# A change to a kernel

A Trainium2 kernel in Tile for eight cores. Each change is traced through the code before it is run; then its result is given, and at the end why.

## The inputs

From the reference program:

~~~python
kernel_name = 'mk_seq_postln_d1_jaxref_r8_65a276'
~~~

The reference program's inputs, by name, type and shape, before any split over the cores:

~~~text
L0_attn_hidden: bfloat16 [8, 256, 128]
L0_attn_W_in: bfloat16 [128, 1028]
L0_attn_dt_bias: bfloat16 [4]
L0_attn_A_log: bfloat16 [4]
L0_attn_norm_weight: bfloat16 [256]
L0_attn_W_out: bfloat16 [256, 128]
L0_ffn_shared_w1: bfloat16 [128, 512]
L0_ffn_shared_b1: bfloat16 [512]
L0_ffn_shared_w2: bfloat16 [512, 128]
L0_ffn_shared_b2: bfloat16 [128]
L0_ffn_router_w: bfloat16 [128, 8]
L0_ffn_router_b: bfloat16 [8]
L0_ffn_exp_w1: bfloat16 [8, 128, 512]
L0_ffn_exp_b1: bfloat16 [8, 512]
L0_ffn_exp_w2: bfloat16 [8, 512, 128]
L0_ffn_exp_b2: bfloat16 [8, 128]
~~~

## The kernel

This version passes the check below.

~~~python
import ml_dtypes
import numpy as np
from concourse import mybir
BF = mybir.dt.bfloat16
F32 = mybir.dt.float32
I32 = mybir.dt.int32
ACT = mybir.ActivationFunctionType
ALU = mybir.AluOpType
ENG = mybir.EngineType
PI = float(np.pi)
def input_shard_spec():
    return {"L0_attn_hidden": (("core_a", "core_b", "hbm"), None, None)}
def kernel(tc, ins, outs):
    nc = tc.nc
    out = outs[0]
    g = lambda n: ins[n]
    hid, W_in = g("L0_attn_hidden"), g("L0_attn_W_in")
    PE, ACTE, DVE, POOL, SP = nc.tensor, nc.scalar, nc.vector, nc.gpsimd, nc.sync
    u = np.arange(128)
    tri_np = (u[:, None] <= u[None, :]).astype(np.float32)
    mask_np = np.where(u[None, :] < u[:, None], -1e30, 0.0)
    hsel_np = (u[:, None] // 32 == np.arange(4)[None, :]).astype(np.float32)
    cb_np = np.concatenate([tri_np, np.ones((128, 128)), mask_np, hsel_np], axis=1)
    invf = (1.0 / 10000.0 ** (np.arange(32, dtype=np.float32) / 32)) / (2 * np.pi)
    cf_np = np.tile(invf, 4)[:, None].astype(np.float32).view(ml_dtypes.bfloat16)
    cb_d = nc.inline_tensor(np.concatenate([cb_np.astype(ml_dtypes.bfloat16), cf_np], axis=1), name="cb_const")
    with (
        tc.sbuf_pool(name="w", bufs=1) as wp,
        tc.sbuf_pool(name="a", bufs=1) as ap,
        tc.sbuf_pool(name="hs", bufs=4) as hsp,
        tc.psum_pool(name="ps", bufs=1) as ps,
        tc.manual_schedule(engines={ENG.Activation, ENG.DVE, ENG.PE, ENG.Pool, ENG.SP}),
    ):
        TT, TS, STT = DVE.tensor_tensor, DVE.tensor_scalar, DVE.scalar_tensor_tensor
        act, mm = ACTE.activation, PE.matmul
        def T(shape, dt, name):
            return ap.tile(shape, dt, name=name)
        def W(shape, name):
            return wp.tile(shape, BF, name=name)
        def P(shape, dt, name, tag):
            return ps.tile(shape, dt, name=name, tag=tag)
        x = W([128, 2, 128], "x")
        SP.dma_start(out=x[:], in_=hid[0].rearrange("(c p) d -> p c d", p=128))
        cb = W([128, 390], "cb")
        ACTE.dma_start(out=cb[:], in_=cb_d[:, :])
        win = W([128, 516], "win")
        win2 = W([128, 512], "win2")
        SP.dma_start(out=win[:], in_=W_in[:, 512:1028])
        SP.dma_start(out=win2[:], in_=W_in[:, 0:512])
        ACTE.preload_act_table_set("natural_log_exp_and_others")
        identb = W([128, 128], "identb")
        POOL.memset(identb[:], 1.0)
        POOL.affine_select(out=identb[:], in_=identb[:], pattern=[[-1, 128]], compare_op=ALU.is_equal, fill=0.0, base=0, channel_multiplier=1)
        dtb = W([1, 4], "dtb")
        POOL.dma_start(out=dtb[:], in_=g("L0_attn_dt_bias")[None, :])
        alog = W([128, 4], "alog")
        POOL.dma_start(out=alog[:], in_=g("L0_attn_A_log")[None, :].to_broadcast([128, 4]))
        consts = {}
        for nm, v in (("mhalf", -0.5), ("halfpi", PI / 2), ("eps6", 1e-6), ("eps5", 1e-5)):
            t = wp.tile([128, 1], F32, name=nm)
            POOL.memset(t[:], v)
            consts[nm] = t
        mhalf, halfpi, eps6, eps5 = (consts[k] for k in ("mhalf", "halfpi", "eps6", "eps5"))
        w1t = [W([128, 1, 512], "w1s"), W([128, 4, 512], "w1a"), W([128, 4, 512], "w1b")]
        wr = [W([128, 1, 512], "wrs"), W([128, 4, 512], "wra"), W([128, 4, 512], "wrb")]
        srcs = [g("L0_ffn_shared_w1")[None, :, :], g("L0_ffn_exp_w1")[0:4], g("L0_ffn_exp_w1")[4:8]]
        bsrc = [g("L0_ffn_shared_b1")[None, :], g("L0_ffn_exp_b1")[0:4], g("L0_ffn_exp_b1")[4:8]]
        w2t = [W([128, 1, 4, 128], "w2s"), W([128, 4, 4, 128], "w2a"), W([128, 4, 4, 128], "w2b")]
        w2src = [g("L0_ffn_shared_w2")[None, :, :], g("L0_ffn_exp_w2")[0:4], g("L0_ffn_exp_w2")[4:8]]
        wout = W([128, 2, 128], "wout")
        nw = W([128, 2], "nw")
        rwp = W([128, 8], "rwp")
        rwr = W([128, 8], "rwr")
        b2 = W([9, 128], "b2")
        def load_w1(k):
            n = srcs[k].shape[0]
            SP.dma_start(out=w1t[k][0:127], in_=srcs[k][:, 0:127, :].rearrange("e d f -> d e f"))
            SP.dma_start(out=wr[k][:], in_=srcs[k][:, 127, :][None, :, :].to_broadcast([128, n, 512]))
            SP.dma_start(out=w1t[k][127:128], in_=bsrc[k][None, :, :])
        load_w1(0)
        load_w1(1)
        SP.dma_start(out=wout[:], in_=g("L0_attn_W_out").rearrange("(c p) d -> p c d", p=128))
        SP.dma_start(out=nw[:], in_=g("L0_attn_norm_weight").rearrange("(c p) -> p c", p=128))
        SP.dma_start(out=rwp[0:127, :], in_=g("L0_ffn_router_w")[0:127, :])
        SP.dma_start(out=rwr[:], in_=g("L0_ffn_router_w")[127:128, :].to_broadcast([128, 8]))
        SP.dma_start(out=rwp[127:128, :], in_=g("L0_ffn_router_b")[None, :])
        SP.dma_start(out=w2t[0][:], in_=w2src[0].rearrange("e (p j) d -> p e j d", j=4))
        load_w1(2)
        for k in (1, 2):
            SP.dma_start(out=w2t[k][:], in_=w2src[k].rearrange("e (p j) d -> p e j d", j=4))
        SP.dma_start(out=b2[0:8, :], in_=g("L0_ffn_exp_b2")[:, :])
        SP.dma_start(out=b2[8:9, :], in_=g("L0_ffn_shared_b2")[None, :])
        def w1v(e):
            return w1t[0][:, 0, :] if e == 0 else w1t[1 + (e - 1) // 4][:, (e - 1) % 4, :]
        def w2v(e):
            return w2t[0][:, 0] if e == 0 else w2t[1 + (e - 1) // 4][:, (e - 1) % 4]
        def fold(e):
            k, i = (0, 0) if e == 0 else (1 + (e - 1) // 4, (e - 1) % 4)
            POOL.tensor_tensor(out=w1t[k][0:127, i, :], in0=w1t[k][0:127, i, :], in1=wr[k][0:127, i, :], op=ALU.subtract)
        tri256, trib = cb[:, 0:256], cb[:, 0:128]
        onesb, maskb, hsel = cb[:, 128:256], cb[:, 256:384], cb[:, 384:388]
        cf = cb[:, 388:390].bitcast(F32)
        ones_row = W([1, 128], "ones_row")
        DVE.memset(ones_row[:], 1.0)
        xT = T([128, 258], BF, "xT")
        DVE.memset(xT[:, 256:258], 0.0)
        x1T = [T([128, 128], BF, f"x1T_{c}") for c in range(2)]
        for c in range(2):
            DVE.memset(x1T[c][96:128, :], 1.0)
        xt_ps = P([128, 256], BF, "xt_ps", "b0")
        for c in range(2):
            PE.transpose(xt_ps[:, c * 128:(c + 1) * 128], x[:, c, :], identb[:])
        DVE.tensor_copy(out=xT[:, 0:256], in_=xt_ps[:])
        dt_ps = P([128, 2, 2, 4], F32, "dt_ps", "b1")
        for sh in range(2):
            for c in range(2):
                mm(dt_ps[:, sh, c, :], lhsT=xT[:, sh + c * 128: sh + c * 128 + 128], rhs=win[:, 512:516],
                   start=(sh == 0 and c == 0), stop=False, skip_group_check=True)
        mm(dt_ps[:], lhsT=ones_row[:], rhs=dtb[0:1, None, None, :].to_broadcast([1, 2, 2, 4]), start=False, stop=True, skip_group_check=True)
        pb = P([128, 2, 256], F32, "pb", "b3")
        pc = P([128, 2, 256], F32, "pc", "b4")
        px = P([128, 2, 256], F32, "px", "b5")
        pz = P([128, 2, 256], F32, "pz", "b6")
        for eo in range(2):
            mm(pb[:, eo, :], lhsT=win[:, eo:256:2], rhs=xT[:, 0:256], start=True, stop=True)
        for eo in range(2):
            mm(pc[:, eo, :], lhsT=win[:, 256 + eo:512:2], rhs=xT[:, 0:256], start=True, stop=True)
        for c in range(2):
            mm(pz[:, c, :], lhsT=win2[:, c * 128:(c + 1) * 128], rhs=xT[:, 0:256], start=True, stop=True)
        vm = T([128, 2, 2, 4], F32, "vm")
        TS(out=vm[:], in0=dt_ps[:], scalar1=40.0, scalar2=None, op0=ALU.min)
        ee = T([128, 2, 2, 4], F32, "ee")
        act(ee[:], vm[:], ACT.Exp)
        ll = T([128, 2, 2, 4], F32, "ll")
        act(ll[:], ee[:], ACT.Ln, bias=1.0)
        eA = T([128, 4], F32, "eA")
        act(eA[:], alog[:], ACT.Exp)
        ACTE.preload_act_table_set("silu_and_others")
        dth = T([128, 2, 4], BF, "dth")
        TT(out=dth[:], in0=dt_ps[:, 0], in1=ll[:, 0], op=ALU.max)
        dt = T([128, 2, 2, 4], F32, "dt")
        TT(out=dt[:], in0=dt_ps[:], in1=ll[:], op=ALU.max)
        dtl = T([128, 2, 4], BF, "dtl")
        TT(out=dtl[:], in0=dt[:, 0], in1=dth[:], op=ALU.subtract)
        eAb = eA[:, None, :].to_broadcast([128, 2, 4])
        dta = T([128, 2, 4], BF, "dta")
        STT(out=dta[:], in0=dt[:, 0], scalar=-1.0, in1=eAb, op0=ALU.mult, op1=ALU.mult)
        ndta = T([128, 2, 4], BF, "ndta")
        TT(out=ndta[:], in0=dt[:, 0], in1=eAb, op=ALU.mult)
        cum = [P([128, 128], F32, f"cum{c}", ["b2", "b0"][c]) for c in range(2)]
        for c in range(2):
            steps = [(t, b) for t in (dth, dtl) for b in range(c + 1)]
            for n, (t, b) in enumerate(steps):
                for h in range(4):
                    mm(cum[c][32 * h:32 * h + 32, :], lhsT=t[:, b, h:h + 1].to_broadcast([128, 32]), rhs=(trib if b == c else onesb),
                       start=(n == 0), stop=(n == len(steps) - 1), skip_group_check=True, tile_position=(0, 32 * h))
        bc = T([128, 2, 4, 128], BF, "bc")
        DVE.tensor_copy(out=bc[:, 0, 0:2, :], in_=pb[:, :, 0:128])
        act(bc[:, 0, 2:4, :], pc[:, :, 0:128], ACT.Copy)
        sz = T([128, 2, 256], BF, "sz")
        act(sz[:], pz[:], ACT.Silu)
        sn = [T([128, 128], BF, f"sn{c}") for c in range(2)]
        cs = [T([128, 128], BF, f"cs{c}") for c in range(2)]
        S2PI = 2 * PI * (1 - 2.0 ** -22)
        for c in range(2):
            ki = T([128, 128], I32, f"ki{c}")
            TS(out=ki[:], in0=cum[c][:], scalar1=cf, scalar2=None, op0=ALU.mult)
            fr = T([128, 128], F32, f"fr{c}")
            STT(out=fr[:], in0=cum[c][:], scalar=cf, in1=ki[:], op0=ALU.mult, op1=ALU.subtract)
            fa = T([128, 128], F32, f"fa{c}")
            STT(out=fa[:], in0=fr[:], scalar=-1.0, in1=fr[:], op0=ALU.mult, op1=ALU.max)
            act(sn[c][:], fr[:], ACT.Sin, scale=S2PI)
            act(cs[c][:], fa[:], ACT.Sin, scale=-S2PI, bias=halfpi[:, 0:1])
        ACTE.preload_act_table_set("natural_log_exp_and_others")
        for c in range(2):
            mm(px[:, c, :], lhsT=xT[:, c * 128:(c + 1) * 128], rhs=win2[:, 256:512], start=True, stop=True)
        D = T([128, 3, 4, 128], BF, "D")
        q_ps = P([128, 2, 4], F32, "q_ps", "b2")
        prod = T([128, 2, 2, 128], BF, "prod")
        def decay(k, tag):
            sb, tb = ((0, 0), (0, 1), (1, 1))[k]
            da = P([128, 4, 128], F32, f"da{k}", tag)
            steps = [(trib, ndta[:, sb, :, None].to_broadcast([128, 4, 128]))]
            if sb == tb:
                steps.append((identb[:], maskb[:, None, :].to_broadcast([128, 4, 128])))
            else:
                steps.append((onesb, dta[:, sb, :, None].to_broadcast([128, 4, 128])))
            for n, (l, r) in enumerate(steps):
                mm(da[:], lhsT=l, rhs=r, start=(n == 0), stop=False, skip_group_check=True)
            for h in range(4):
                mm(da[:, h, :], lhsT=dta[:, tb, h:h + 1].to_broadcast([128, 128]), rhs=trib, start=False, stop=(h == 3), skip_group_check=True)
            return da
        def rope_products(c):
            p1 = T([128, 4, 128], BF, f"p1_{c}")
            p2 = T([128, 4, 128], BF, f"p2_{c}")
            TT(out=p2[:], in0=bc[:, c], in1=sn[c][:, None, :].to_broadcast([128, 4, 128]), op=ALU.mult)
            TT(out=p1[:], in0=bc[:, c], in1=cs[c][:, None, :].to_broadcast([128, 4, 128]), op=ALU.mult)
            return p1, p2
        er = T([128, 2, 2, 128], BF, "er")
        orr = T([128, 2, 2, 128], BF, "orr")
        def rope_sums(c, p1, p2):
            TT(out=er[:, c], in0=p1[:, 0::2, :], in1=p2[:, 1::2, :], op=ALU.subtract)
            TT(out=orr[:, c], in0=p2[:, 0::2, :], in1=p1[:, 1::2, :], op=ALU.add)
        def qprod(c):
            POOL.tensor_tensor(out=prod[:, c], in0=bc[:, c, 0:2, :], in1=bc[:, c, 2:4, :], op=ALU.mult)
            for eo in range(2):
                mm(q_ps[:, c, :], lhsT=prod[:, c, eo, :], rhs=hsel, start=(c == 0 and eo == 0), stop=(eo == 1), skip_group_check=True)
        whh = T([128, 2, 4], F32, "whh")
        gq = T([128, 2, 4], F32, "gq")
        xw = T([128, 2, 4, 64], BF, "xw")
        xg = T([128, 2, 4, 64], BF, "xg")
        def weigh(c, dst, wt):
            TT(out=dst[:, c], in0=px[:, c, :].rearrange("p (h q) -> p h q", h=4), in1=wt[:, c, :, None].to_broadcast([128, 4, 64]), op=ALU.mult)
        def gqc(c):
            STT(out=gq[:, c, :], in0=q_ps[:, c, :], scalar=-0.5, in1=dt[:, 1, c, :], op0=ALU.mult, op1=ALU.mult)
        da0 = decay(0, "b7")
        qprod(0)
        POOL.tensor_tensor(out=whh[:], in0=dt[:, 0], in1=dt[:, 1], op=ALU.add)
        POOL.tensor_scalar(out=whh[:], in0=whh[:], scalar1=0.5, scalar2=None, op0=ALU.mult)
        da1 = decay(1, "b0")
        pA = rope_products(0)
        act(D[:, 0], da0[:], ACT.Exp)
        act(bc[:, 1, 0:2, :], pb[:, :, 128:256], ACT.Copy)
        act(bc[:, 1, 2:4, :], pc[:, :, 128:256], ACT.Copy)
        rope_sums(0, *pA)
        gqc(0)
        M = T([128, 3, 4, 128], BF, "M")
        s = [P([128, 3, 128], F32, f"s{h}", ["b3", "b4", "b6", "b1"][h]) for h in range(4)]
        def scores(sb, t0, t1, col):
            for k, t in enumerate((er, orr)):
                for h in range(4):
                    rs = slice(32 * h, 32 * h + 32)
                    mm(s[h][:, col:col + t1 - t0, :], lhsT=t[rs, sb, 0, :], rhs=t[rs, t0:t1, 1, :], start=(k == 0), stop=(k == 1), skip_group_check=True, tile_position=(32 * h, 0))
        fold(0)
        scores(0, 0, 1, 0)
        weigh(0, xw, whh)
        weigh(0, xg, gq)
        pB = rope_products(1)
        yT = [P([128, 2, 128], F32, f"yT{c}", ["b7", "b5"][c]) for c in range(2)]
        def y_first(c):
            for pr in range(2):
                mm(yT[c][:, pr, :], lhsT=xg[:, c, 2 * pr:2 * pr + 2, :], rhs=identb[:], start=(pr == 0), stop=False, skip_group_check=True)
        def y_add(c, blk, sb, h, stop):
            po = slice(64 * (h % 2), 64 * (h % 2) + 64)
            mm(yT[c][po, h // 2, :], lhsT=xw[:, sb, h, :], rhs=M[:, blk, h, :], start=False, stop=stop, skip_group_check=True)
        qprod(1)
        y_first(0)
        for h in range(4):
            TT(out=M[:, 0, h, :], in0=s[h][:, 0, :], in1=D[:, 0, h, :], op=ALU.mult)
        for h in range(4):
            y_add(0, 0, 0, h, True)
        gqc(1)
        da2 = decay(2, "b2")
        act(D[:, 1], da1[:], ACT.Exp)
        rope_sums(1, *pB)
        act(D[:, 2], da2[:], ACT.Exp)
        wo = W([128, 2, 128], "wo")
        POOL.tensor_tensor(out=wo[:], in0=wout[:], in1=nw[:, :, None].to_broadcast([128, 2, 128]), op=ALU.mult)
        fold(1)
        scores(0, 1, 2, 1)
        scores(1, 1, 2, 2)
        MB = lambda h: TT(out=M[:, 1:3, h, :], in0=s[h][:, 1:3, :], in1=D[:, 1:3, h, :], op=ALU.mult)
        yg = [T([128, 2, 128], BF, f"yg{c}") for c in range(2)]
        sq = [T([128, 2, 128], BF, f"sq{c}") for c in range(2)]
        o_ps = [P([128, 132], F32, f"o{c}", ["b0", "b5"][c]) for c in range(2)]
        small = lambda nm: T([128, 1], F32, nm)
        r1 = [T([128, 128], F32, f"r1{c}") for c in range(2)]
        x1b = [T([128, 128], BF, f"x1b{c}") for c in range(2)]
        def gate(c):
            TT(out=yg[c][:], in0=yT[c][:], in1=sz[:, :, c * 128:(c + 1) * 128], op=ALU.mult)
        def oproj(c):
            for k in range(2):
                mm(o_ps[c][:, 128:129], lhsT=sq[c][:, k, :], rhs=onesb[:, 0:1], start=(k == 0), stop=(k == 1), skip_group_check=True)
            for k in range(2):
                mm(o_ps[c][:, 0:128], lhsT=yg[c][:, k, :], rhs=wo[:, k, :], start=(k == 0), stop=(k == 1), skip_group_check=True)
        def rsqrt_act(src, scale, eps, nm):
            l, r = small("l" + nm), small("r" + nm)
            act(l[:], src, ACT.Ln, scale=scale, bias=eps[:, 0:1])
            act(r[:], l[:], ACT.Exp, scale=-0.5)
            return r
        def rsqrt_pool(src, scale, eps, nm):
            l, r = small("l" + nm), small("r" + nm)
            TS(out=l[:], in0=src, scalar1=scale, scalar2=eps, op0=ALU.mult, op1=ALU.add)
            POOL.tensor_tensor(out=r[:], in0=l[:], in1=mhalf[:], op=ALU.pow)
            return r
        def stats(src, nm):
            st, mv = T([128, 6], F32, f"st{nm}"), T([128, 2], F32, f"mv{nm}")
            DVE.bn_stats(out=st[:], in_=src)
            DVE.bn_aggr(out=mv[:], in_=st[:])
            return mv
        def norm(out_, src, mv, r):
            TS(out=out_, in0=src, scalar1=mv[:, 0:1], scalar2=r[:, 0:1], op0=ALU.subtract, op1=ALU.mult)
        def resid(c, r):
            STT(out=r1[c][:], in0=o_ps[c][:, 0:128], scalar=r[:, 0:1], in1=x[:, c], op0=ALU.mult, op1=ALU.add)
        def tr(c, tag):
            xp = P([128, 128], BF, f"x1t{c}", tag)
            PE.transpose(xp[:], x1b[c][:], identb[:])
            DVE.tensor_copy(out=x1T[c][0:127, :], in_=xp[0:127, :])
        gate(0)
        act(sq[0][:], yg[0][:], ACT.Square)
        oproj(0)
        weigh(1, xw, whh)
        weigh(1, xg, gq)
        fold(2)
        rr = rsqrt_act(o_ps[0][:, 128:129], 1.0 / 256, eps6, "ra")
        y_first(1)
        MB(0)
        resid(0, rr)
        mv = stats(r1[0][:], "a")
        rr = rsqrt_act(mv[:, 1:2], 1.0, eps5, "la")
        ACTE.preload_act_table_set("gelu_and_others")
        MB(1)
        norm(x1b[0][:], r1[0][:], mv, rr)
        tr(0, "b2")
        fold(3)
        POOL.tensor_tensor(out=rwp[0:127, :], in0=rwp[0:127, :], in1=rwr[0:127, :], op=ALU.subtract)
        fold(4)
        MB(2)
        MB(3)
        for h in range(4):
            y_add(1, 1, 0, h, False)
            y_add(1, 2, 1, h, True)
        acc = [T([128, 128], F32, f"acc{c}") for c in range(2)]
        every = [wp.tile([128, 8, 128], BF, name=f"every{c}") for c in range(2)]
        items = [(c, e) for c in range(2) for e in range(9)]
        hts = {}
        cbn, cbb = {}, {}
        ybank = {}
        def ffn1(i):
            c, e = items[i]
            hp = P([128, 4, 128], F32, f"h_{c}_{e}", ["b3", "b4", "b6", "b1"][i % 4])
            for j in range(4):
                mm(hp[:, j, :], lhsT=w1v(e)[:, j::4], rhs=x1T[c][:], start=True, stop=True)
            ht = hsp.tile([128, 4, 128], BF, name=f"ht_{c}_{e}", tag="ht")
            act(ht[:], hp[:], ACT.Gelu)
            hts[i] = ht
        def ffn2(i):
            c, e = items[i]
            if i % 4 == 0:
                ybank[0] = P([128, 4, 128], F32, f"y_{i}", ["b7", "b2"][(i // 4) % 2])
            yp = ybank[0][:, i % 4, :]
            ht = hts.pop(i)
            for j in range(4):
                mm(yp, lhsT=ht[:, j, :], rhs=w2v(e)[:, j, :], start=(j == 0), stop=(j == 3))
            def add():
                if e == 0:
                    TT(out=acc[c][:], in0=yp, in1=x1b[c][:], op=ALU.add)
                else:
                    STT(out=acc[c][:], in0=yp, scalar=cbn[c][:, e - 1:e], in1=acc[c][:], op0=ALU.mult, op1=ALU.add)
            return add
        def router1(c):
            lg = P([128, 8], F32, f"lg{c}", "b0")
            mm(lg[:], lhsT=x1T[c][:], rhs=rwp[:], start=True, stop=True)
            mx = T([128, 8], F32, f"mx{c}")
            DVE.max(out=mx[:], in_=lg[:])
            df = T([128, 8], F32, f"df{c}")
            TS(out=df[:], in0=lg[:], scalar1=mx[:, 0:1], scalar2=None, op0=ALU.subtract)
            mk = T([128, 8], F32, f"mk{c}")
            TS(out=mk[:], in0=lg[:], scalar1=mx[:, 1:2], scalar2=None, op0=ALU.is_ge)
            th = T([128, 8], F32, f"th{c}")
            act(th[:], df[:], ACT.Tanh, scale=0.5)
            return mk, th
        def router2(c, mk, th):
            om = T([128, 8], F32, f"om{c}")
            TS(out=om[:], in0=th[:], scalar1=-1.0, scalar2=1.0, op0=ALU.mult, op1=ALU.add)
            DVE.reciprocal(out=om[:], in_=om[:])
            ex = T([128, 8], F32, f"ex{c}")
            STT(out=ex[:], in0=th[:], scalar=1.0, in1=om[:], op0=ALU.add, op1=ALU.mult)
            em = T([128, 8], F32, f"em{c}")
            TT(out=em[:], in0=ex[:], in1=mk[:], op=ALU.mult)
            zz, se, dn, rc = small(f"zz{c}"), small(f"se{c}"), small(f"dn{c}"), small(f"rc{c}")
            DVE.tensor_reduce(out=zz[:], in_=ex[:], axis=mybir.AxisListType.X, op=ALU.add)
            DVE.tensor_reduce(out=se[:], in_=em[:], axis=mybir.AxisListType.X, op=ALU.add)
            STT(out=dn[:], in0=zz[:], scalar=1e-9, in1=se[:], op0=ALU.mult, op1=ALU.add)
            DVE.reciprocal(out=rc[:], in_=dn[:])
            cn = T([128, 8], F32, f"cn{c}")
            TS(out=cn[:], in0=em[:], scalar1=rc[:, 0:1], scalar2=None, op0=ALU.mult)
            cx = T([128, 9], BF, f"cx{c}")
            POOL.memset(cx[:, 8:9], 1.0)
            POOL.tensor_copy(out=cx[:, 0:8], in_=cn[:])
            cbn[c], cbb[c] = cn, cx
        def bias2(c):
            ctp = P([9, 128], BF, f"ctp{c}", "b0")
            PE.transpose(ctp[:], cbb[c][:], identb[:])
            ct = T([9, 128], BF, f"ct{c}")
            DVE.tensor_copy(out=ct[:], in_=ctp[:])
            by = P([128, 128], F32, f"by{c}", "b0")
            mm(by[:], lhsT=ct[:], rhs=b2[:], start=True, stop=True)
            TT(out=acc[c][:], in0=by[:], in1=acc[c][:], op=ALU.add)
        mine = [T([128, 128], BF, f"mine{c}") for c in range(2)]
        def send(c):
            with tc.collective(replica_groups=[list(range(8))], shared_outs=[every[c][:]], sems=1) as col:
                (recv,) = col.sems
                col.remote_dma_broadcast_einops(every[c][:], mine[c][:], remote_sem=recv, repeat="R p f -> S p R f")
                col.wait_inc(recv, 16, acquire=[every[c][:]])
            SP.dma_start(out=out[:, c * 128:(c + 1) * 128, :].rearrange("r p d -> p r d"), in_=every[c][:])
        adds = {}
        st = {}
        def step(i):
            if i + 2 < len(items):
                ffn1(i + 2)
            adds[i] = ffn2(i)
        ffn1(0)
        ffn1(1)
        mk_th = router1(0)
        gate(1)
        router2(0, *mk_th)
        step(0)
        adds[0]()
        fold(5)
        fold(6)
        act(sq[1][:], yg[1][:], ACT.Square)
        step(1)
        adds[1]()
        oproj(1)
        rr = rsqrt_pool(o_ps[1][:, 128:129], 1.0 / 256, 1e-6, "rb")
        step(2)
        adds[2]()
        resid(1, rr)
        mv = stats(r1[1][:], "b")
        rr = rsqrt_pool(mv[:, 1:2], 1.0, 1e-5, "lb")
        fold(7)
        step(3)
        adds[3]()
        bias2(0)
        norm(x1b[1][:], r1[1][:], mv, rr)
        tr(1, "b5")
        fold(8)
        step(4)
        adds[4]()
        mk_th = router1(1)
        step(5)
        adds[5]()
        router2(1, *mk_th)
        for i in (6, 7, 8):
            step(i)
            adds[i]()
        mv = stats(acc[0][:], "fa")
        rr = rsqrt_pool(mv[:, 1:2], 1.0, 1e-5, "fa")
        for i in (9, 10):
            step(i)
            adds[i]()
        norm(mine[0][:], acc[0][:], mv, rr)
        send(0)
        for i in (11, 12, 13):
            step(i)
            adds[i]()
        bias2(1)
        for i in range(14, 18):
            step(i)
            if i == 15:
                ACTE.preload_act_table_set("natural_log_exp_and_others")
            adds[i]()
        mv = stats(acc[1][:], "fb")
        rr = rsqrt_act(mv[:, 1:2], 1.0, eps5, "fb")
        norm(mine[1][:], acc[1][:], mv, rr)
        send(1)
~~~

## The check

Each version is built for the chip and then run in the instruction-level simulator with its race detector on. The run must end, and the outputs must be finite and agree with the reference within bounds. A version can fail by a data race, a semaphore race, a deadlock, NaN or inf, wrong values, a read of memory that it has not written, or a refusal by the build. The simulator fills memory that was never written with NaN and refuses most reads of bytes that still belong to an earlier tile. Tile gives a tile its slot at its first write; tiles of one tag take their slots in the order in which the code first writes them, while other ready work may be reordered; a deadlock over slots is found when the kernel is built.

## Change 1, to the kernel above

~~~diff
--- before.py
+++ after.py
@@ -96,7 +96,8 @@
             return w2t[0][:, 0] if e == 0 else w2t[1 + (e - 1) // 4][:, (e - 1) % 4]
         def fold(e):
             k, i = (0, 0) if e == 0 else (1 + (e - 1) // 4, (e - 1) % 4)
-            POOL.tensor_tensor(out=w1t[k][0:127, i, :], in0=w1t[k][0:127, i, :], in1=wr[k][0:127, i, :], op=ALU.subtract)
+            eng = DVE if e == 8 else POOL
+            eng.tensor_tensor(out=w1t[k][0:127, i, :], in0=w1t[k][0:127, i, :], in1=wr[k][0:127, i, :], op=ALU.subtract)
         tri256, trib = cb[:, 0:256], cb[:, 0:128]
         onesb, maskb, hsel = cb[:, 128:256], cb[:, 256:384], cb[:, 384:388]
         cf = cb[:, 388:390].bitcast(F32)
@@ -155,22 +156,24 @@
                     mm(cum[c][32 * h:32 * h + 32, :], lhsT=t[:, b, h:h + 1].to_broadcast([128, 32]), rhs=(trib if b == c else onesb),
                        start=(n == 0), stop=(n == len(steps) - 1), skip_group_check=True, tile_position=(0, 32 * h))
         bc = T([128, 2, 4, 128], BF, "bc")
-        DVE.tensor_copy(out=bc[:, 0, 0:2, :], in_=pb[:, :, 0:128])
-        act(bc[:, 0, 2:4, :], pc[:, :, 0:128], ACT.Copy)
+        DVE.tensor_copy(out=bc[:, :, 0:2, :].rearrange("p c e t -> p e c t"), in_=pb[:].rearrange("p e (c t) -> p e c t", c=2))
+        act(bc[:, :, 2:4, :].rearrange("p c e t -> p e c t"), pc[:].rearrange("p e (c t) -> p e c t", c=2), ACT.Copy)
         sz = T([128, 2, 256], BF, "sz")
         act(sz[:], pz[:], ACT.Silu)
         sn = [T([128, 128], BF, f"sn{c}") for c in range(2)]
         cs = [T([128, 128], BF, f"cs{c}") for c in range(2)]
         S2PI = 2 * PI * (1 - 2.0 ** -22)
-        for c in range(2):
-            ki = T([128, 128], I32, f"ki{c}")
-            TS(out=ki[:], in0=cum[c][:], scalar1=cf, scalar2=None, op0=ALU.mult)
-            fr = T([128, 128], F32, f"fr{c}")
-            STT(out=fr[:], in0=cum[c][:], scalar=cf, in1=ki[:], op0=ALU.mult, op1=ALU.subtract)
-            fa = T([128, 128], F32, f"fa{c}")
-            STT(out=fa[:], in0=fr[:], scalar=-1.0, in1=fr[:], op0=ALU.mult, op1=ALU.max)
-            act(sn[c][:], fr[:], ACT.Sin, scale=S2PI)
-            act(cs[c][:], fa[:], ACT.Sin, scale=-S2PI, bias=halfpi[:, 0:1])
+        ki = [T([128, 128], I32, f"ki{c}") for c in range(2)]
+        fr = [T([128, 128], F32, f"fr{c}") for c in range(2)]
+        fa = [T([128, 128], F32, f"fa{c}") for c in range(2)]
+        for c in range(2):
+            TS(out=ki[c][:], in0=cum[c][:], scalar1=cf, scalar2=None, op0=ALU.mult)
+        for c in range(2):
+            STT(out=fr[c][:], in0=cum[c][:], scalar=cf, in1=ki[c][:], op0=ALU.mult, op1=ALU.subtract)
+            act(sn[c][:], fr[c][:], ACT.Sin, scale=S2PI)
+        for c in range(2):
+            STT(out=fa[c][:], in0=fr[c][:], scalar=-1.0, in1=fr[c][:], op0=ALU.mult, op1=ALU.max)
+            act(cs[c][:], fa[c][:], ACT.Sin, scale=-S2PI, bias=halfpi[:, 0:1])
         ACTE.preload_act_table_set("natural_log_exp_and_others")
         for c in range(2):
             mm(px[:, c, :], lhsT=xT[:, c * 128:(c + 1) * 128], rhs=win2[:, 256:512], start=True, stop=True)
@@ -201,29 +204,26 @@
         def rope_sums(c, p1, p2):
             TT(out=er[:, c], in0=p1[:, 0::2, :], in1=p2[:, 1::2, :], op=ALU.subtract)
             TT(out=orr[:, c], in0=p2[:, 0::2, :], in1=p1[:, 1::2, :], op=ALU.add)
-        def qprod(c):
-            POOL.tensor_tensor(out=prod[:, c], in0=bc[:, c, 0:2, :], in1=bc[:, c, 2:4, :], op=ALU.mult)
-            for eo in range(2):
-                mm(q_ps[:, c, :], lhsT=prod[:, c, eo, :], rhs=hsel, start=(c == 0 and eo == 0), stop=(eo == 1), skip_group_check=True)
+        def qprod():
+            for c in range(2):
+                POOL.tensor_tensor(out=prod[:, c], in0=bc[:, c, 0:2, :], in1=bc[:, c, 2:4, :], op=ALU.mult)
+            for c in range(2):
+                for eo in range(2):
+                    mm(q_ps[:, c, :], lhsT=prod[:, c, eo, :], rhs=hsel, start=(c == 0 and eo == 0), stop=(eo == 1), skip_group_check=True)
         whh = T([128, 2, 4], F32, "whh")
         gq = T([128, 2, 4], F32, "gq")
         xw = T([128, 2, 4, 64], BF, "xw")
         xg = T([128, 2, 4, 64], BF, "xg")
         def weigh(c, dst, wt):
             TT(out=dst[:, c], in0=px[:, c, :].rearrange("p (h q) -> p h q", h=4), in1=wt[:, c, :, None].to_broadcast([128, 4, 64]), op=ALU.mult)
-        def gqc(c):
-            STT(out=gq[:, c, :], in0=q_ps[:, c, :], scalar=-0.5, in1=dt[:, 1, c, :], op0=ALU.mult, op1=ALU.mult)
         da0 = decay(0, "b7")
-        qprod(0)
+        da1 = decay(1, "b0")
+        qprod()
         POOL.tensor_tensor(out=whh[:], in0=dt[:, 0], in1=dt[:, 1], op=ALU.add)
         POOL.tensor_scalar(out=whh[:], in0=whh[:], scalar1=0.5, scalar2=None, op0=ALU.mult)
-        da1 = decay(1, "b0")
         pA = rope_products(0)
-        act(D[:, 0], da0[:], ACT.Exp)
-        act(bc[:, 1, 0:2, :], pb[:, :, 128:256], ACT.Copy)
-        act(bc[:, 1, 2:4, :], pc[:, :, 128:256], ACT.Copy)
         rope_sums(0, *pA)
-        gqc(0)
+        STT(out=gq[:], in0=q_ps[:], scalar=-0.5, in1=dt[:, 1], op0=ALU.mult, op1=ALU.mult)
         M = T([128, 3, 4, 128], BF, "M")
         s = [P([128, 3, 128], F32, f"s{h}", ["b3", "b4", "b6", "b1"][h]) for h in range(4)]
         def scores(sb, t0, t1, col):
@@ -232,10 +232,12 @@
                     rs = slice(32 * h, 32 * h + 32)
                     mm(s[h][:, col:col + t1 - t0, :], lhsT=t[rs, sb, 0, :], rhs=t[rs, t0:t1, 1, :], start=(k == 0), stop=(k == 1), skip_group_check=True, tile_position=(32 * h, 0))
         fold(0)
+        fold(1)
         scores(0, 0, 1, 0)
         weigh(0, xw, whh)
         weigh(0, xg, gq)
-        pB = rope_products(1)
+        act(D[:, 0], da0[:], ACT.Exp)
+        act(D[:, 1], da1[:], ACT.Exp)
         yT = [P([128, 2, 128], F32, f"yT{c}", ["b7", "b5"][c]) for c in range(2)]
         def y_first(c):
             for pr in range(2):
@@ -243,22 +245,20 @@
         def y_add(c, blk, sb, h, stop):
             po = slice(64 * (h % 2), 64 * (h % 2) + 64)
             mm(yT[c][po, h // 2, :], lhsT=xw[:, sb, h, :], rhs=M[:, blk, h, :], start=False, stop=stop, skip_group_check=True)
-        qprod(1)
+        da2 = decay(2, "b2")
+        act(D[:, 2], da2[:], ACT.Exp)
         y_first(0)
         for h in range(4):
             TT(out=M[:, 0, h, :], in0=s[h][:, 0, :], in1=D[:, 0, h, :], op=ALU.mult)
         for h in range(4):
             y_add(0, 0, 0, h, True)
-        gqc(1)
-        da2 = decay(2, "b2")
-        act(D[:, 1], da1[:], ACT.Exp)
-        rope_sums(1, *pB)
-        act(D[:, 2], da2[:], ACT.Exp)
+        pB = rope_products(1)
+        nwf = wp.tile([128, 2], F32, name="nwf")
+        POOL.tensor_copy(out=nwf[:], in_=nw[:])
         wo = W([128, 2, 128], "wo")
-        POOL.tensor_tensor(out=wo[:], in0=wout[:], in1=nw[:, :, None].to_broadcast([128, 2, 128]), op=ALU.mult)
-        fold(1)
-        scores(0, 1, 2, 1)
-        scores(1, 1, 2, 2)
+        for k in range(2):
+            act(wo[:, k, :], wout[:, k, :], ACT.Copy, scale=nwf[:, k:k + 1])
+        fold(2)
         MB = lambda h: TT(out=M[:, 1:3, h, :], in0=s[h][:, 1:3, :], in1=D[:, 1:3, h, :], op=ALU.mult)
         yg = [T([128, 2, 128], BF, f"yg{c}") for c in range(2)]
         sq = [T([128, 2, 128], BF, f"sq{c}") for c in range(2)]
@@ -298,30 +298,29 @@
             DVE.tensor_copy(out=x1T[c][0:127, :], in_=xp[0:127, :])
         gate(0)
         act(sq[0][:], yg[0][:], ACT.Square)
+        rope_sums(1, *pB)
         oproj(0)
+        scores(0, 1, 2, 1)
+        scores(1, 1, 2, 2)
+        rr = rsqrt_act(o_ps[0][:, 128:129], 1.0 / 256, eps6, "ra")
         weigh(1, xw, whh)
-        weigh(1, xg, gq)
-        fold(2)
-        rr = rsqrt_act(o_ps[0][:, 128:129], 1.0 / 256, eps6, "ra")
-        y_first(1)
-        MB(0)
         resid(0, rr)
         mv = stats(r1[0][:], "a")
         rr = rsqrt_act(mv[:, 1:2], 1.0, eps5, "la")
         ACTE.preload_act_table_set("gelu_and_others")
+        MB(0)
+        norm(x1b[0][:], r1[0][:], mv, rr)
         MB(1)
-        norm(x1b[0][:], r1[0][:], mv, rr)
         tr(0, "b2")
+        weigh(1, xg, gq)
+        MB(2)
+        MB(3)
         fold(3)
         POOL.tensor_tensor(out=rwp[0:127, :], in0=rwp[0:127, :], in1=rwr[0:127, :], op=ALU.subtract)
-        fold(4)
-        MB(2)
-        MB(3)
-        for h in range(4):
-            y_add(1, 1, 0, h, False)
-            y_add(1, 2, 1, h, True)
+        for e in (4, 5, 6, 7):
+            fold(e)
         acc = [T([128, 128], F32, f"acc{c}") for c in range(2)]
-        every = [wp.tile([128, 8, 128], BF, name=f"every{c}") for c in range(2)]
+        every = [wp.tile([64, 8, 256], BF, name=f"every{c}") for c in range(2)]
         items = [(c, e) for c in range(2) for e in range(9)]
         hts = {}
         cbn, cbb = {}, {}
@@ -377,7 +376,7 @@
             TS(out=cn[:], in0=em[:], scalar1=rc[:, 0:1], scalar2=None, op0=ALU.mult)
             cx = T([128, 9], BF, f"cx{c}")
             POOL.memset(cx[:, 8:9], 1.0)
-            POOL.tensor_copy(out=cx[:, 0:8], in_=cn[:])
+            DVE.tensor_copy(out=cx[:, 0:8], in_=cn[:])
             cbn[c], cbb[c] = cn, cx
         def bias2(c):
             ctp = P([9, 128], BF, f"ctp{c}", "b0")
@@ -391,9 +390,9 @@
         def send(c):
             with tc.collective(replica_groups=[list(range(8))], shared_outs=[every[c][:]], sems=1) as col:
                 (recv,) = col.sems
-                col.remote_dma_broadcast_einops(every[c][:], mine[c][:], remote_sem=recv, repeat="R p f -> S p R f")
+                col.remote_dma_broadcast_einops(every[c][:], mine[c][:], remote_sem=recv, repeat="R (a b) f -> S a R (b f)", sizes={"b": 2})
                 col.wait_inc(recv, 16, acquire=[every[c][:]])
-            SP.dma_start(out=out[:, c * 128:(c + 1) * 128, :].rearrange("r p d -> p r d"), in_=every[c][:])
+            SP.dma_start(out=out[:, c * 128:(c + 1) * 128, :].rearrange("r (a b) d -> a r (b d)", b=2), in_=every[c][:])
         adds = {}
         st = {}
         def step(i):
@@ -403,36 +402,39 @@
         ffn1(0)
         ffn1(1)
         mk_th = router1(0)
+        y_first(1)
+        for h in range(4):
+            y_add(1, 1, 0, h, False)
+            y_add(1, 2, 1, h, True)
+        step(0)
         gate(1)
+        act(sq[1][:], yg[1][:], ACT.Square)
+        fold(8)
         router2(0, *mk_th)
-        step(0)
         adds[0]()
-        fold(5)
-        fold(6)
-        act(sq[1][:], yg[1][:], ACT.Square)
         step(1)
-        adds[1]()
         oproj(1)
         rr = rsqrt_pool(o_ps[1][:, 128:129], 1.0 / 256, 1e-6, "rb")
+        adds[1]()
         step(2)
-        adds[2]()
         resid(1, rr)
         mv = stats(r1[1][:], "b")
         rr = rsqrt_pool(mv[:, 1:2], 1.0, 1e-5, "lb")
-        fold(7)
+        adds[2]()
         step(3)
-        adds[3]()
-        bias2(0)
         norm(x1b[1][:], r1[1][:], mv, rr)
         tr(1, "b5")
-        fold(8)
+        adds[3]()
         step(4)
         adds[4]()
-        mk_th = router1(1)
         step(5)
         adds[5]()
+        bias2(0)
+        step(6)
+        mk_th = router1(1)
+        adds[6]()
         router2(1, *mk_th)
-        for i in (6, 7, 8):
+        for i in (7, 8):
             step(i)
             adds[i]()
         mv = stats(acc[0][:], "fa")
~~~

### Trace

1. The hunks, in the diff's order.
 - `fold`: e=8 moves to DVE; `w1t[2][0:127, 3, :]`, `wr[2]`.
 - `bc` is filled by two whole copies from `pb` (b3) and `pc` (b4); the sine chain is split into three loops over `ki`, `fr`, `fa`.
 - `qprod` does both c at once; `gqc` becomes one STT over `q_ps` (b2); `decay(1, "b0")` precedes `qprod()`.
 - `fold(1)`, `D[:, 1]`, `da2` (b2) and `D[:, 2]` come earlier; `rope_products(1)` comes later.
 - `wo` is made by ACT with a new fp32 tile `nwf`.
 - `rope_sums(1)`, the later `scores`, `weigh(1)`, `MB` and the folds are reordered.
 - `every` becomes [64, 8, 256]; `send` and the output DMA are re-laid out.
 - `cx` is copied by DVE; `y_first(1)`/`y_add(1)` move after `router1(0)`; the steps, adds, `bias2(0)` and `router1(1)` are reordered.

2. `fold(8)`. Is the result ready for its reader? `ffn1(8)` is issued by `step(6)`, and `fold(8)` stands after `gate(1)`, before `adds[0]()`. The inputs are loaded by `load_w1(2)`. Both SBUF inputs start at partition 0, so the Trainium skill's warning about two Vector inputs starting in different quadrants does not apply. POOL's folds 5, 6 and 7 touch indices 0, 1 and 2 of that tile; DVE touches 3.

3. `bc`. Do the shapes match? `bc[:, :, 0:2, :]` rearranged to p e c t is [128,2,2,128] with free steps 128, 512, 1. `pb` [128,2,256] split as e (c t) is [128,2,2,128] with steps 256, 128, 1. Element (e=1, c=1, t) goes from `pb[1, 128+t]` to `bc[1, 1, t]`, the same as the removed `pb[:, :, 128:256]` copy. `pc` goes to indices 2:4 alike. Each source is 512 fp32, one bank, and DVE and ACT both read PSUM legally. All eight (c, e) planes are written before `prod` or `rope_products` reads them.

4. Sine chain. `ki[c]`, `fr[c]` and `fa[c]` are separate named tiles. ACT order becomes sn0, sn1, cs0, cs1, all before the table preload. `cum[0]` (b2) and `cum[1]` (b0) are last read by `fr[0]` and `fr[1]`.

5. `decay(1, "b0")` then `qprod()`. Can PE block for ever? da1 needs `cum[1]` freed, by `fr[1]` on DVE, which waits only for the cum matmuls already issued. `q_ps` needs `cum[0]` freed, by `fr[0]`. Nothing DVE runs before those needs da1.

6. `q_ps` bits. The first matmul (c=0, eo=0) has start and clears the bank's bits. (0,1) adds; (1,0) has no start and finds its columns clear, so it overwrites; (1,1) adds. This is the Trainium skill's idiom on the PSUM page: one `first_mm` per bank, later groups in disjoint columns. The single `gq` STT reads [128,2,4], `dt[:, 1]` is [128,2,4], and all of `gq` is written.

7. First scores. s0..s3 take b3, b4, b6, b1. `pb` and `pc` are freed by the copies of step 3, `pz` by Silu, `dt_ps` by `dt`. All readers were issued earlier and depend on nothing later. This now matters because the second half of `pb` used to be read by a late ACT copy; that copy is gone.

8. `da2` in b2 needs `q_ps` freed. Its reader `gq` on DVE follows `rope_sums(0)` and the q matmuls, both ahead of da2. ACT then runs D0, D1, D2, and `y_first(0)` takes b7 after D0 reads da0. On PE, da2 stands before `y_first(0)`, so D2 does not wait behind a blocked matmul.

9. `wo`. Who writes `nwf`? `POOL.tensor_copy(out=nwf[:], in_=nw[:])`, after the DMA into `nw`. ACT reads `wout[:, k, :]` with scale `nwf[:, k:k + 1]`, a [128,1] fp32 pointer operand; the Trainium skill states that ACTIVATE takes scale as a per-partition pointer. Values are wout times the norm weight for chunk k, as before. `oproj(0)` reads later.

10. Later scores. Does a start in column 1 or 2 damage column 0? `scores(0, 1, 2, 1)` clears the bits of s[h], not its data, and column 0 was complete and read by `M[:, 0]`. For column 1 the k=0 then k=1 pair finishes before `scores(1, 1, 2, 2)` clears again. Each row tile h has its own bank. `rope_sums(1)` is above these scores, fed by `pB`, which is above `gate(0)`. `MB(0)` follows both scores.

11. b0: o0 needs da1 freed by D1, issued well before. b2: x1t0 needs da2 freed by D2. b5: yT1 needs `px` freed; both `weigh(1, ...)` lines come before `y_first(1)`. o1 needs yT1 freed by `gate(1)`, and x1t1 needs o1 freed by the `rsqrt_pool` TS and `resid(1)`, both before `tr(1, "b5")`.

12. Hidden banks: h0 in b3 needs `MB(0)`, h1 `MB(1)`, h2 `MB(2)`, h3 `MB(3)`; all four are above `ffn1(0)`. `y_add(1)` reads M[1] and M[2] and xw[0], xw[1], all written.

13. Is there a circle in the first FFN trips? PE: h0, h1, lg0, yT1, h2, ffn2(0), h3, ffn2(1), oproj(1), h4. DVE: lg0 reads, `gate(1)`, `fold(8)`, `router2(0)`, add 0, the rb TS, add 1. ACT: gelu0, gelu1, tanh, gelu2, Square, gelu3. `gate(1)` waits for yT1. ffn2(1) shares b7 with add 0's read and waits for it; add 0 waits for tanh, which stands behind gelu1 only. `oproj(1)` waits for Square, which waits for `gate(1)`. The rb TS waits for `oproj(1)`, ahead of h4. No edge returns.

14. Middle and last trips. y_0 holds b7 for i=0..3; y_4 takes b2 after the x1t0 copy; y_8 takes b7 after adds[3]; y_12 b2; y_16 b7. ht slots: ht 4 reuses ht 0 after ffn2(0). `adds[1]` needs `cbn[0]`, set by `router2(0)` earlier. `bias2(0)` falls after adds[5], when acc[0] exists, and adds[8] closes before the stats. b0 order is lg0, ctp0, by0, lg1, ctp1, by1, each reader above the next writer. `ffn1(9)` at `step(7)` reads x1T[1] from `tr(1)`. `router2(1)` precedes adds[10].

15. `cx`: POOL writes column 8, DVE columns 0:8; `bias2` reads both.

16. `send`. Sizes: 64·8·256 = 131072 = 8·128·128, so `every` is fully written. Row p = 2a+b lands at partition a, offset b·128+f, and the output DMA maps `(a b) d -> a r (b d)` identically. Does the source step partitions in a later dim? The Trainium skill warns that an SBUF-side view such as `(k p) f -> p k f` mis-addresses. Here `(a b) f` is in natural order: a steps 2 partitions, b steps 1, which collapse to 128 partitions of step 1. If the builder left them as two dims, b would be applied inside a row. Its body is not printed. The destination steps partitions in a only. The count `wait_inc(recv, 16, ...)` is unaltered, and 64 also divides by 16; how the builder splits increments is likewise not printed. This stays as residual risk.

17. Space: `every` grows by 2 KiB per partition each, `nwf` by a few bytes; the large weights total near 27 KiB, so the limit is far away.

18. Weighing. Bank reuse, the bits, the folds and the router all close on printed lines. The riskiest new access is the partition split of `mine` in `send`; it closes as far as the printed strings show, through the matching `r (a b) d -> a r (b d)` and the collapsible `(a b)`. The forecast is a pass.

Verdict before the run: it passes the check (chance of passing: 75 in 100).

### Result

The version passed the check.

## Why change 1 passed

A near version read memory that it had not written, or went out of bounds:

~~~text
concourse.bass_interp.WorkerFailure: Worker process crashed during simulation: 3 (exit code 1), 8 (exit code 1)
Worker 3 raised ValueError: every0_419: access pattern [[16384, 8], [1, 16384]] at element offset 0, with 2-byte elements, spans bytes [0, 32768) of each partition, counted from the tensor's first byte there, but the tensor's bytes there are [0, 2048). On trn2 a run past the end does not wrap into the next partition: it lands on whatever is allocated after the tensor in the same one. Keep the access inside the tensor, or allocate one tensor that covers the whole range
(The other workers' errors are in this exception's `raised`, and on stderr.)
~~~

From that version to this one:

~~~diff
--- before.py
+++ after.py
@@ -321,5 +321,5 @@
             fold(e)
         acc = [T([128, 128], F32, f"acc{c}") for c in range(2)]
-        every = [wp.tile([128, 1024], BF, name=f"every{c}") for c in range(2)]
+        every = [wp.tile([64, 8, 256], BF, name=f"every{c}") for c in range(2)]
         items = [(c, e) for c in range(2) for e in range(9)]
         hts = {}
@@ -391,7 +391,7 @@
             with tc.collective(replica_groups=[list(range(8))], shared_outs=[every[c][:]], sems=1) as col:
                 (recv,) = col.sems
-                col.remote_dma_broadcast_einops(every[c][:], mine[c][:], remote_sem=recv, repeat="R (a b) f -> S (R a) (b f)", sizes={"b": 8})
+                col.remote_dma_broadcast_einops(every[c][:], mine[c][:], remote_sem=recv, repeat="R (a b) f -> S a R (b f)", sizes={"b": 2})
                 col.wait_inc(recv, 16, acquire=[every[c][:]])
-            SP.dma_start(out=out[:, c * 128:(c + 1) * 128, :].rearrange("r (a b) d -> r a (b d)", b=8), in_=every[c][:].rearrange("(r a) f -> r a f", a=16))
+            SP.dma_start(out=out[:, c * 128:(c + 1) * 128, :].rearrange("r (a b) d -> a r (b d)", b=2), in_=every[c][:])
         adds = {}
         st = {}
~~~

The change could most easily have broken at `send`, where the gathered tile is read out to `out`. The rule is on a skill page and in the message: an SBUF-side DMA access takes its partition from dim 0 alone, and later steps run along that partition's bytes.

In the near version `every` was [128, 1024] and the output DMA read `every[c][:].rearrange("(r a) f -> r a f", a=16)`. Sixteen rows of 1024 make a dim-0 step of 16384 elements, count 8. The `a` and `f` dims merge into a run of 16384, which is 32768 bytes, where the tensor has 2048. The message prints exactly `[[16384, 8], [1, 16384]]` on `every0_419`. It names no instruction; the numbers fit this read.

Here `wp.tile([64, 8, 256]...)` and `in_=every[c][:]` leave `a` as the only partition dim: 64 partitions of 2048 elements, 4096 bytes, all inside the tile. The reordering falls on `out`, in DRAM, through `"r (a b) d -> a r (b d)"`. The eight pushes add 2 each, so 16 is met, and `acquire=[every[c][:]]` holds the output read until then. The source `(a b)` is in natural order, 2a+b, and the passing run shows that it came through. No chip run is shown.

The trace in hindsight. The forecast was right. Step 16 decided it, but looked for the partition split in `mine` and the push, without forming the output DMA's read of `every`, where the near version failed. Its doubts about the builder's split and the count rested on lines left out; the pass settles them for the simulator only.

Step 5, "waits only for the cum matmuls already issued": `fr[1]` also reads `ki[1]` and `cf`, and follows the `bc` copy, which reads `pb`. Step 13, "which stands behind gelu1 only": the tanh also needs `df`, from the DVE reads of lg0. Neither adds a cycle. The bank, shape and space counts recount correctly: three weight sets of 9216 bytes make 27 KiB.

To carry over. When a gathered SBUF tile is re-laid out, write out the access pattern of every DMA that touches it, the read-out included. Check that only dim 0 steps partitions and that the later dims fit inside one partition's bytes.
